# A change to a kernel

A Trainium2 kernel in raw Bass. Each change is traced through the code before it is run; then its result is given, and at the end why.

## The inputs

From the reference program:

~~~python
kernel_name = 'mk_gps_d2_gnn_r16_a80ff8'
~~~

The reference program's inputs, by name, type and shape:

~~~text
x: float32 [6250, 256]
src: int32 [100000]
dst: int32 [100000]
edge_weight: float32 [100000]
L0_gnn_w1: float32 [256, 256]
L0_gnn_gamma1: float32 [256]
L0_gnn_beta1: float32 [256]
L0_gnn_w2: float32 [256, 256]
L0_gnn_eps_weight: float32 [1]
L0_gnn_gamma_h: float32 [256]
L0_gnn_beta_h: float32 [256]
L0_mix_wq: float32 [256, 256]
L0_mix_bq: float32 [256]
L0_mix_wk: float32 [256, 256]
L0_mix_bk: float32 [256]
L0_mix_wv: float32 [256, 256]
L0_mix_bv: float32 [256]
L0_mix_wo: float32 [256, 256]
L0_mix_bo: float32 [256]
L0_ffn_router_w: float32 [32, 256]
L0_ffn_router_b: float32 [32]
L0_ffn_W1: float32 [32, 256, 64]
L0_ffn_b1: float32 [32, 64]
L0_ffn_W2: float32 [32, 64, 256]
L0_ffn_b2: float32 [32, 256]
L1_gnn_W1: float32 [256, 256]
L1_gnn_b1: float32 [256]
L1_gnn_W2: float32 [256, 256]
L1_gnn_b2: float32 [256]
L1_mix_W_qk: float32 [2, 256, 256]
L1_mix_b_qk: float32 [2, 256]
L1_mix_W_v: float32 [256, 256]
L1_mix_b_v: float32 [256]
L1_mix_gamma: float32 [256]
L1_mix_beta: float32 [256]
L1_ffn_W_fx: float32 [256, 512]
L1_ffn_b_fx: float32 [512]
L1_ffn_W_x: float32 [256, 512]
L1_ffn_b_x: float32 [512]
L1_ffn_W_slice: float32 [64, 64]
L1_ffn_b_slice: float32 [64]
L1_ffn_W_q: float32 [64, 64]
L1_ffn_W_k: float32 [64, 64]
L1_ffn_W_v: float32 [64, 64]
L1_ffn_W_out: float32 [512, 256]
L1_ffn_b_out: float32 [256]
L1_ffn_temperature: float32 [1, 8, 1, 1]
~~~

## The kernel

This version passes the check below. Parts that the changes do not touch are left out, as marked.

~~~python
from contextlib import ExitStack
import concourse.bass as bass
from concourse import mybir
F32 = mybir.dt.float32
I32 = mybir.dt.int32
BF16 = mybir.dt.bfloat16
ALU = mybir.AluOpType
ACT = mybir.ActivationFunctionType
AX = mybir.AxisListType
N, E, D = 6250, 100000, 256
P = 128
C = D // P
BODY = 2 * P
FULL = N // BODY
LAST = N - FULL * BODY
NTILE = 2 * FULL + 1
# ... lines 17 to 21 left out
WIN = 128
NW = (FULL + 1) * BODY
COLS = 512
NBLK = -(-N // COLS)
FAR = 65536.0
HEADS, EXPERTS, HID = 8, 32, 64
SLICES, SDIM = 64, 64
# ... lines 29 to 31 left out
def wait(eng, sem, value, gate=None):
    if isinstance(value, int):
        if value > 0:
            eng.wait_ge(sem, value)
        return
    eng.wait_ge(sem, value)
    if gate is not None:
        eng.sem_inc(gate, 1)
# ... lines 40 to 43 left out
def rows(ap, i, tiles, width=None):
# ... lines 45 to 62 left out
                def _(pool):
                    for s in self.sems:
                        pool.sem_clear(s)
        self.ctx.close()
    def sem(self, name):
        if name in POOL_DMA:
            return self.pool_dma(name)
        s = self.ctx.enter_context(self.nc.semaphore(name + self.tag))
        self.sems.append(s)
        return s
# ... lines 73 to 88 left out
        self.first, self.last = n == 0, n == FULL
        self.tiles = (LAST,) if self.last else (P, P)
        self.w, self.k, self.wt = self.tiles[0], len(self.tiles), sum(self.tiles)
def pipeline(eng, *steps):
    for p in range(FULL + 1 + max(lag for _, lag in steps)):
        for step, lag in steps:
            if 0 <= p - lag <= FULL:
                step(Unit(p - lag))
def free(eng, sem, u, step=1, gate=None):
    wait(eng, sem, (u.n - (SLOTS - 1)) * step, gate)
class Slots:
    def __init__(self, st, name, shape, dt=F32, dma=None):
# ... lines 101 to 105 left out
    def part(self, u):
        return self.buf[u.j][0:u.w, 0:u.k, :]
    def load(self, eng, u, src):
        eng.dma_start(self.part(u), rows(src, u.n, u.tiles)).then_inc(self.sem[u.j], 16)
    def store(self, eng, u, dst, width=None):
        eng.dma_start(rows(dst, u.n, u.tiles), self.part(u) if width is None else self.buf[u.j][0:u.w, 0:u.k, 0:width]).then_inc(self.sem[u.j], 16)
    def landed(self, eng, u, gate=None, of=1):
        wait(eng, self.sem[u.j], 16 * of * (u.r + 1), gate)
    def sent(self, eng, u, gate=None):
# ... lines 115 to 118 left out
class PipedNorm:
    def __init__(self, st, tag, src, width=D, dma="pool", xn=None):
# ... lines 121 to 128 left out
        self.gate = st.sem("norm_gate" + tag)
# ... lines 130 to 140 left out
    def root(self, pool, u, gate):
        wait(pool, self.ve_done, u.n + 1, gate)
        free(pool, self.xn_done, u, gate=gate)
# ... lines 144 to 172 left out
                def load(dst, src):
                    sp.dma_start(dst, src, allow_slow_non_contiguous=True).then_inc(wld, 16)
                    nload[0] += 1
# ... lines 176 to 314 left out
def stage_front(nc, kit, a, d):
    k = kit
    with Stage(nc, kit) as st:
# ... lines 318 to 323 left out
        one_done, turned, xnT_done, key_psum, z_done, e_done, kf_done, sum_done, gsp, gpool = (
            st.sem(n) for n in "one_done turned xnT_done key_psum z_done e_done kf_done sum_done gsp gpool".split())
        with nc.Block() as block:
            @block.sync
            def _(sp):
                def load(u):
                    free(sp, nm.xn_done, u, gate=gsp)
                    x.load(sp, u, a["x"])
                pipeline(sp, (load, 0))
            @block.gpsimd
            def _(pool):
                def store(u):
                    wait(pool, nm.xn_done, u.n + 1, gpool)
                    nm.xn.store(pool, u, d.xn, D)
                pipeline(pool, (lambda u: nm.root(pool, u, gpool), 0), (store, 1))
                nm.xn.all_sent(pool)
# ... lines 340 to 362 left out
            def _(act):
# ... lines 364 to 368 left out
                def exp(u):
# ... lines 370 to 375 left out
            def _(pe):
                pe.wait_ge(one_done, SLOTS)
                def turn(u):
                    wait(pe, nm.xn_done, u.n + 1)
                    wait(pe, xnT_done, u.n)
                    pe_turn(k, pe, k.bank[0], nm.xn[u], u.tiles, turned)
                def sums(u):
# ... lines 383 to 443 left out
def tile_rows(ap, i, w):
    return ap[bass.ds(i * P, w), :]
# ... lines 446 to 449 left out
class Side:
    XN = 3
    longest, follows = 1, False
    def __init__(self, st, a, d):
        self.st, self.k, self.a, self.d = st, st.kit, a, d
        self.xnT = st.sb("side_xnT", [P, C, P])
        self.loaded = [st.sem(f"side_loaded{j}") for j in range(self.XN)]
        self.turned, self.xnT_done = st.sem("side_turned"), st.sem("side_xnT_done")
        self.sp, self.act, self.dve, self.pe = (self.move, 0), {2: [(self.copy_xnT, 0)]}, {}, {0: [(self.turn, 0)]}
        self.make()
    def engine(self, sp=None, act=None, dve=None, pe=None):
        self.e_sp, self.e_act, self.e_dve, self.e_pe = sp, act, dve, pe
# ... lines 462 to 465 left out
    def turn(self, i, w):
        pe, k = self.e_pe, self.k
        self.has_loaded(pe, i)
        wait(pe, self.xnT_done, i)
        for c in range(C):
            ins = pe.transpose(k.bank[2][:, c * P:c * P + w], self.xn[self.slot(i)][0:w, c * P:(c + 1) * P], k.ident[0:w, 0:w])
        ins.then_inc(self.turned, 1)
    def copy_xnT(self, i, w):
        act = self.e_act
        wait(act, self.turned, i + 1)
        wait(act, self.xnT_read, i)
        act.activation(self.xnT[:, :, 0:w], chunks(self.k.bank[2])[:, :, 0:w], ACT.Copy).then_inc(self.xnT_done, 1)
    def sp_end(self, sp):
        pass
class LinearAttention(Side):
    def make(self):
        st = self.st
# ... lines 483 to 492 left out
        (self.q_psum, self.e_done, self.q_done, self.nrm_psum, self.nr_done, self.qn_done, self.mix_psum,
         self.s_done, self.back, self.half, self.xm_done, self.sent) = (
            st.sem("side_" + n) for n in "q_psum e_done q_done nrm_psum nr_done qn_done mix_psum s_done back half xm_done sent".split())
# ... lines 496 to 500 left out
    def engine(self, sp=None, act=None, dve=None, pe=None):
# ... lines 502 to 504 left out
    def move(self, i, w):
        sp, d = self.e_sp, self.d
        wait(sp, self.xm_done, i - self.XN + 1)
        sp.dma_start(self.xn[self.slot(i)][0:w, :], tile_rows(d.xn, i, w)).then_inc(self.loaded[self.slot(i)], 16)
        sp.dma_start(self.x[self.slot(i)][0:w, :], tile_rows(self.a["x"], i, w)).then_inc(self.loaded[self.slot(i)], 16)
# ... lines 510 to 515 left out
    def send(self, i):
        sp, d, w = self.e_sp, self.d, width(i)
        sp.wait_ge(self.xm_done, i + 1)
        sp.dma_start(tile_rows(d.xm, i, w), self.xm[0:w, :]).then_inc(self.sent, 16)
# ... lines 520 to 532 left out
    def exp(self, i, w):
# ... lines 534 to 561 left out
    def mix(self, i, w):
# ... lines 563 to 576 left out
    def turn_back(self, i, w):
# ... lines 578 to 580 left out
        for c in range(C):
            ins = pe.transpose(k.bank[6][0:w, c * P:(c + 1) * P], self.s[:, c, 0:w], k.ident[:])
# ... lines 583 to 591 left out
class KeySums(Side):
    def make(self):
        st = self.st
        self.loads = 1
        self.xn = [st.sb(f"side_xn{j}", [P, D + 1]) for j in range(self.XN)]
        self.z = st.sb("side_z", [P, D])
        (self.k_psum, self.z_done, self.e_done, self.summed, self.one) = (st.sem("side_" + n) for n in "k_psum z_done e_done summed one".split())
        self.xnT_read = self.k_psum
        self.pe.update({4: [(self.keys, 0)], 6: [(self.sum, 1)]})
        self.act.update({13: [(self.exp, 0)]})
        self.dve.update({(1, "a"): [(self.add_bias, 0)]})
    def engine(self, sp=None, act=None, dve=None, pe=None):
# ... lines 604 to 607 left out
    def move(self, i, w):
        sp = self.e_sp
        wait(sp, self.summed, i - self.XN + 1)
        sp.dma_start(self.xn[self.slot(i)][0:w, 0:D], tile_rows(self.d.xn, i, w)).then_inc(self.loaded[self.slot(i)], 16)
    def keys(self, i, w):
        pe, k = self.e_pe, self.k
        wait(pe, self.xnT_done, i + 1)
        wait(pe, self.z_done, i)
        for c in range(C):
            ins = pe.matmul(k.bank[3][0:w, 0:D], self.xnT[:, c, 0:w], k.wkv1[:, c, 0:D], start=(c == 0), stop=(c == C - 1))
        ins.then_inc(self.k_psum, 1)
    def add_bias(self, i, w):
        dve, k = self.e_dve, self.k
        wait(dve, self.k_psum, i + 1)
        wait(dve, self.summed, i)
        dve.tensor_tensor(self.z[0:w, :], k.bank[3][0:w, 0:D], k.bkv1[0:w, 0:D], ALU.add).then_inc(self.z_done, 1)
    def exp(self, i, w):
        act = self.e_act
        wait(act, self.z_done, i + 1)
        act.activation(self.z[0:w, :], self.z[0:w, :], ACT.Exp).then_inc(self.e_done, 1)
    def sum(self, i, w):
        pe, k = self.e_pe, self.k
        if i == 0:
            pe.wait_ge(self.one, self.XN)
        wait(pe, self.e_done, i + 1)
        for c in range(C):
# ... lines 634 to 640 stand in the diff
        self.d = d
        self.xn = [st.sb(f"side_xn{j}", [P, D]) for j in range(self.XN)]
        self.x = [st.sb(f"side_x{j}", [P, D]) for j in range(self.XN)]
        self.loaded = [st.sem(f"side_loaded{j}") for j in range(self.XN)]
        self.xnT = k.ks[:]
        self.h = [chunks(k.wq0[:, c, :]) for c in range(C)]
# ... lines 647 to 664 stand in the diff
    def has_loaded(self, eng, i):
        eng.wait_ge(self.loaded[i % self.XN], 32 * (i // self.XN + 1))
    def x3(self, i, w):
        return self.k.accT[0:w, :, i * P:(i + 1) * P]
    def heads(self, t, w):
        return t[0:w, :].rearrange("p (h g) -> p h g", g=SLICES)
    def over(self, t, w):
        return t[0:w, :].rearrange("p (h a) -> p h a", a=1).to_broadcast([w, HEADS, SLICES])
    def move(self, i, w):
        sp, d, j = self.e_sp, self.d, i % self.XN
        wait(sp, self.x3_done, i - self.XN + 1)
        sp.dma_start(self.xn[j][0:w, :], tile_rows(d.xn, i, w)).then_inc(self.loaded[j], 16)
        sp.dma_start(self.x[j][0:w, :], tile_rows(d.x2, i, w)).then_inc(self.loaded[j], 16)
        if i >= self.SENT:
# ... lines 679 to 691 stand in the diff
        wait(dve, self.mixed, i - 1)
        dve.tensor_tensor(self.h[i % 2][:, :, 0:w], k.accT[:, :, at], over_halves(k.dinv[:, at], w), ALU.mult).then_inc(self.scaled, 1)
    def relu(self, i, w):
        act, k, h = self.e_act, self.k, self.h[i % 2]
        wait(act, self.scaled, i + 1)
        for c in range(C):
            ins = act.activation(h[:, c, 0:w], h[:, c, 0:w], ACT.Relu, bias=k.bg2c[:, c:c + 1])
        ins.then_inc(self.h_done, 1)
    def turn2(self, i, w):
        pe, k = self.e_pe, self.k
# ... lines 702 to 704 left out
        for c in range(C):
            ins = pe.transpose(k.bank[2][:, c * P:c * P + w], self.xn[i % self.XN][0:w, c * P:(c + 1) * P], k.ident[0:w, 0:w])
        ins.then_inc(self.turned2, 1)
    def copy_xnT2(self, i, w):
        act = self.e_act
        wait(act, self.turned2, i + 1)
        wait(act, self.mixed, i)
        act.activation(self.xnT[:, :, 0:w], chunks(self.k.bank[2])[:, :, 0:w], ACT.Copy).then_inc(self.xnT_done, 1)
    def mix(self, i, w):
        pe, k = self.e_pe, self.k
# ... lines 715 to 718 left out
        for c in range(C):
            ins = pe.matmul(k.bank[2][0:w, c * P:(c + 1) * P], self.h[i % 2][:, c, 0:w], k.ident[:], start=False, stop=(c == C - 1))
        ins.then_inc(self.mixed, 1)
    def combine(self, i, w):
        dve, k, j, x3 = self.e_dve, self.k, i % self.XN, self.x3(i, w)
# ... lines 724 to 735 left out
    def root(self, i, w):
        act, k = self.e_act, self.k
# ... lines 738 to 740 left out
    def normalise(self, i, w):
        dve, x3, xn3 = self.e_dve, self.x3(i, w), self.xn3[i % self.LG]
# ... lines 743 to 746 left out
        wait(dve, self.summed, i - self.LG + 1)
        dve.tensor_scalar(xn3[0:w, :].rearrange("p (c n) -> p c n", c=C), x3, self.mv[0:w, 0:1], self.rs[0:w, :], ALU.subtract, ALU.mult).then_inc(self.xn3_done, 1)
    def turn3(self, i, w):
        pe, k = self.e_pe, self.k
        wait(pe, self.xn3_done, i + 1)
        for c in range(C):
            ins = pe.transpose(k.bank[2][:, c * P:c * P + w], self.xn3[i % self.LG][0:w, c * P:(c + 1) * P], k.ident[0:w, 0:w])
        ins.then_inc(self.turned3, 1)
    def copy_xnT3(self, i, w):
        act = self.e_act
        wait(act, self.turned3, i + 1)
        wait(act, self.lg_psum, i - 1)
        act.activation(self.xnT3[i % 2][:, :, 0:w], chunks(self.k.bank[2])[:, :, 0:w], ACT.Copy).then_inc(self.xnT3_done, 1)
    def logits(self, i, w):
# ... lines 761 to 766 stand in the diff
    def below_max(self, i, w):
# ... lines 768 to 774 stand in the diff
        wait(dve, self.mx_done, i + 1)
        dve.tensor_tensor(self.heads(lg, w), self.heads(lg, w), self.over(mx, w), ALU.subtract).then_inc(self.sub_done, 1)
    def exp(self, i, w):
        act, lg = self.e_act, self.lg[i % self.LG]
        wait(act, self.sub_done, i + 1)
        act.activation(lg[0:w, :], lg[0:w, :], ACT.Exp).then_inc(self.e_done, 1)
    def weights(self, i, w):
        dve, lg = self.e_dve, self.lg[i % self.LG]
        wait(dve, self.e_done, i + 1)
        wait(dve, self.sw_done, i)
        dve.tensor_reduce(self.tot[0:w, :], self.heads(lg, w), AX.X, ALU.add).then_inc(self.tot_done, 1)
        wait(dve, self.tot_done, 2 * i + 1)
        dve.reciprocal(self.tot[0:w, :], self.tot[0:w, :]).then_inc(self.tot_done, 1)
        wait(dve, self.tot_done, 2 * i + 2)
        dve.tensor_tensor(self.heads(lg, w), self.heads(lg, w), self.over(self.tot, w), ALU.mult).then_inc(self.sw_done, 1)
    def sums(self, i, w):
        pe, k, lg = self.e_pe, self.k, self.lg[i % self.LG]
        wait(pe, self.sw_done, i + 1)
        last = i == NTILE - 1
        for q in range(HEADS * SLICES // P):
            sw = lg[0:w, q * P:(q + 1) * P]
# ... lines 796 to 801 stand in the diff
    GW = D + 1 if count else D
    SW = GW + 1 if count else D
    with Stage(nc, kit) as st:
        side = side_of(st, a, d)
        g = [st.sb(f"g{r}", [P, GT, GW]) for r in range(RING)]
        m = [st.sb(f"m{r}", [P, GT, P]) for r in range(ONEHOTS)]
        eq = [st.sb(f"eq{r}", [P, GT, P], BF16) for r in range(ONEHOTS)]
        s = [st.sb(f"s{h}", [P, SW]) for h in range(2)]
        drow = st.sb("drow", [P, P], I32)
# ... lines 811 to 813 left out
        eq_done, m_done, multiplied, copied, window_turned, acc_added, ones_set = (
            st.sem(n) for n in ("eq_done", "m_done", "multiplied", "copied", "window_turned", "acc_added", "ones_set"))
        blank, cleared, row_loaded, dup_done, idx_done, weighted, row_done, scattered, at_loaded, at_turned = (
            st.sem(n) for n in ("blank", "cleared", "row_loaded", "dup_done", "idx_done", "weighted", "row_done", "scattered", "at_loaded", "at_turned"))
        gsp, gact, gpool, fetched = st.sem("gsp"), st.sem("gact"), st.sem("gpool"), st.pool_dma("fetched")
# ... lines 819 to 833 left out
        def main_act(act):
            def copy(n):
                wait(act, multiplied, n + 1)
                wait(act, window_turned, n - 1)
                act.activation(s[n % 2][:], k.bank[n % 2][:, 0:SW], ACT.Copy).then_inc(copied, 1)
            for i in range(ROUNDS):
                for slot in range(2 * GT):
                    if slot == 1 and 0 < i <= NB:
                        copy(2 * i - 1)
                    if slot == 9 and i < NB:
                        copy(2 * i)
                    at_step(side.act, slot, i)
        def main_dve(dve):
            def prepare(n):
# ... lines 848 to 852 left out
                dve.tensor_tensor(eq[r][:], k.iota[:].rearrange("p (a n) -> p a n", a=1).to_broadcast([P, GT, P]),
                                  k.rel_f[:, e].rearrange("p (u a) -> p u a", a=1).to_broadcast([P, GT, P]), ALU.is_equal).then_inc(eq_done, 1)
                wait(dve, eq_done, n + 1)
                dve.tensor_tensor(m[r][:], eq[r][:], k.ew_f[:, e].rearrange("p (u a) -> p u a", a=1).to_broadcast([P, GT, P]), ALU.mult).then_inc(m_done, 1)
            def finish(n):
# ... lines 858 to 863 left out
                at = k.accT[:, :, bass.ds(base, WIN)]
                dve.tensor_tensor(at, chunks(k.bank[7]), at, ALU.add).then_inc(acc_added, 1)
# ... lines 866 to 880 left out
        def main_pe(pe):
            def turn_window(n):
                wait(pe, copied, n + 1)
# ... lines 884 to 889 left out
            def tile(n, u):
                r, o, b = n % RING, n % ONEHOTS, k.bank[n % 2]
                if u == 0:
                    wait(pe, m_done, n + 1)
                    wait(pe, copied, n - 1)
# ... lines 895 to 925 left out
        def general_sp(sp):
# ... lines 927 to 929 left out
            def body(t):
                wait(sp, m_done, t, gsp)
                wait(sp, dup_done, 2 * t, gsp)
# ... lines 933 to 935 left out
            def back(t):
                wait(sp, acc_added, t, gsp)
                sp.dma_start(gw, tile_rows(d.acc, t, P)).then_inc(at_loaded, 16)
            tiles_of_nodes(sp, back)
        def general_pool(pool):
            pool.wait_ge(cleared, 16 * NTILE)
            def body(t):
                wait(pool, idx_done, t + 1, gpool)
                wait(pool, weighted, t, gpool)
                pool.indirect_dma_start(gx, None, table, bass.IndirectOffsetOnAxis(ap=gidx[:], axis=0)).then_inc(fetched, 16)
                wait(pool, row_done, t + 1, gpool)
                wait(pool, scattered, 16 * t, gpool)
                pool.indirect_dma_start(d.acc, bass.IndirectOffsetOnAxis(ap=sidx[:], axis=0), r, None,
                                        bounds_check=N - 1, oob_is_err=False, compute_op=ALU.add).then_inc(scattered, 16)
            tiles_of_edges(pool, body)
            pool.wait_ge(scattered, 16 * NET)
        def general_act(act):
            def body(t):
# ... lines 954 to 957 left out
                act.activation(gw[:, D + 1:AW], k.ones[:, 0:1], ACT.Copy).then_inc(weighted, 1)
            tiles_of_edges(act, body)
        def general_dve(dve):
# ... lines 961 to 980 left out
            def back(t):
# ... lines 982 to 986 left out
                at = k.accT[:, :, bass.ds(t * P, w)]
# ... lines 988 to 1022 left out
            def _(sp):
                side.engine(sp=sp)
                def general(eng):
                    general_sp(eng)
                    main_sp(eng)
                either(sp, main_sp, general)
                side.sp_end(sp)
            @block.gpsimd
            def _(pool):
                either(pool, main_pool, general_pool)
            @block.scalar
            def _(act):
                side.engine(act=act)
                def general(eng):
                    general_act(eng)
                    sides(side.act)
                either(act, main_act, general)
            @block.vector
            def _(dve):
                side.engine(dve=dve)
                either(dve, main_dve, general_dve)
            @block.tensor
            def _(pe):
                side.engine(pe=pe)
                either(pe, main_pe, general_pe)
# ... lines 1048 to 1066 left out
        def _(act):
            act.wait_ge(s1, 1)
            act.activation(sd[:], mv[:, :, 1], ACT.Sqrt, bias=kit.eps[:]).then_inc(s2, 1)
def block_of(i):
    at = i * COLS
    return at, min(COLS, N - at)
def stage_gnn_first(nc, kit, a, d):
    k = kit
    with Stage(nc, kit) as st:
# ... lines 1076 to 1090 left out
        with nc.Block() as block:
# ... lines 1092 to 1095 left out
                def load(dst, src):
                    sp.dma_start(dst, src, allow_slow_non_contiguous=True).then_inc(wld, 16)
                    nload[0] += 1
# ... lines 1099 to 1129 left out
            def _(pe):
                for i in range(NBLK):
                    at, w = block_of(i)
# ... lines 1133 to 1159 left out
            def _(act):
                for i in range(NBLK):
                    at, w = block_of(i)
# ... lines 1163 to 1175 left out
            def _(dve):
                for i in range(NBLK):
                    at, w = block_of(i)
# ... lines 1179 to 1193 left out
                    if 0 <= h < HEADS:
                        at = slice(h * SLICES, (h + 1) * SLICES)
# ... lines 1196 to 1219 left out
def stage_gnn_second(nc, kit, a, d):
    k = kit
    with Stage(nc, kit) as st:
# ... lines 1223 to 1227 left out
        with nc.Block() as block:
            @block.sync
            def _(sp):
                for i in range(NBLK):
                    at, w = block_of(i)
                    wait(sp, kept, i - 1)
                    sp.dma_start(nb[i % 2][:, 0:w], bcast_rows(d.deg[1, at:at + w], w)).then_inc(n_loaded[i % 2], 16)
                    if i == 1:
                        sp.dma_start(k.dinv[:, 0:N], bcast_rows(d.deg[0, 0:N], N)).then_inc(spread, 16)
                sp.wait_ge(spread, 16)
            @block.scalar
            def _(act):
                for i in range(NBLK):
                    at, w = block_of(i)
                    wait(act, u_done, i - 1)
                    for c in range(C):
                        ins = act.activation(hT[i % 2][:, c, 0:w], k.accT[:, c, at:at + w], ACT.Relu, bias=k.t1[:, c:c + 1], scale=k.s1[:, c:c + 1])
                    ins.then_inc(h_done, 1)
            @block.vector
            def _(dve):
                for i in range(NBLK + 1):
                    if i < NBLK:
                        at, w = block_of(i)
# ... lines 1251 to 1255 left out
                    if i > 0:
                        at, w = block_of(i - 1)
# ... lines 1258 to 1262 left out
            def _(pe):
                for i in range(NBLK):
                    at, w = block_of(i)
                    wait(pe, h_done, i + 1)
                    wait(pe, kept, i - 1)
                    for o in range(C):
                        for c in range(C):
                            ins = pe.matmul(k.bank[2 * (i % 2) + o][:, 0:w], k.w2T[:, c, o * P:(o + 1) * P], hT[i % 2][:, c, 0:w], start=(c == 0), stop=(c == C - 1))
                    ins.then_inc(u_done, 1)
        coefficients(nc, st, kit, stats, k.ghc, k.behc, k.s2, k.t2, "2")
class Kept:
# ... lines 1274 to 1277 left out
    def part(self, u):
        return self.view(u)[0:u.w, 0:u.k, :]
def own_rows(k):
    return Kept(lambda u: k.accT[:, :, u.n * BODY:(u.n + 1) * BODY])
def stage_route(nc, kit, a, d):
    k = kit
    LASTT = NTILE - 1
    PART = 13
    with Stage(nc, kit) as st:
# ... lines 1287 to 1292 left out
        r_done, back, x1_done, turned, xnT_done, lg_psum, lg_done, blanked = (
            st.sem(n) for n in "r_done back x1_done turned xnT_done lg_psum lg_done blanked".split())
        gpool = st.sem("gpool")
        with nc.Block() as block:
            @block.sync
            def _(sp):
                def load(u):
                    free(sp, x1_done, u)
                    xm.load(sp, u, d.xm)
                def store(u):
                    wait(sp, x1_done, u.n + 1)
                    x1.store(sp, u, d.x1)
                pipeline(sp, (load, 0), (store, 2))
                x1.all_sent(sp)
            @block.gpsimd
            def _(pool):
                pipeline(pool, (lambda u: nm.root(pool, u, gpool), 1))
            @block.scalar
            def _(act):
                def relu(u):
# ... lines 1313 to 1322 left out
            def _(dve):
# ... lines 1324 to 1332 left out
                def logits(u):
# ... lines 1334 to 1339 left out
            def _(pe):
# ... lines 1341 to 1347 left out
                def turn(u):
                    wait(pe, nm.xn_done, u.n + 1)
                    wait(pe, xnT_done, u.n - 1)
                    pe_turn(k, pe, k.bank[u.n % 2], nm.xn[u], u.tiles, turned)
# ... lines 1352 to 1368 left out
        before = st.sb("before", [P, EXPERTS])
# ... lines 1370 to 1380 left out
        with nc.Block() as block:
            @block.tensor
            def _(pe):
                pe.wait_ge(s1, 6)
                for b, (t, n) in enumerate(cuts):
                    ins = pe.matmul(k.bank[b][:, 0:n * EXPERTS], k.ones[:], flat(one)[:, t * EXPERTS:(t + n) * EXPERTS], start=True, stop=True)
                ins.then_inc(counted, 1)
                for b, (t, n) in enumerate(cuts):
                    ins = pe.matmul(k.bank[4 + b][:, 0:n * EXPERTS], k.upper[:], flat(one)[:, t * EXPERTS:(t + n) * EXPERTS], start=True, stop=True)
                ins.then_inc(placed, 1)
            @block.vector
            def _(dve):
# ... lines 1393 to 1411 left out
                last = run[:, :, LASTT]
# ... lines 1413 to 1431 left out
                for h in range(2):
                    at = slice(h * half, (h + 1) * half)
# ... lines 1434 to 1438 left out
            def _(pool):
                pool.wait_ge(slot_done, 1)
                for t in range(NTILE):
                    w = width(t)
                    pool.indirect_dma_start(d.xs, bass.IndirectOffsetOnAxis(ap=k.slot_i[0:w, t:t + 1], axis=0), k.accT[0:w, t % 2, t // 2 * BODY:(t // 2 + 1) * BODY], None).then_inc(sent, 16)
                pool.wait_ge(sent, 16 * NTILE)
def stage_experts(nc, kit, a, d):
    k = kit
    DEEP = 4
    with Stage(nc, kit) as st:
# ... lines 1449 to 1458 left out
        ones_set, turned, xT_done, hid, h_done, out_psum, y_done = (st.sem(n) for n in "ones_set turned xT_done hid h_done out_psum y_done".split())
        def tiles(eng, *steps):
# ... lines 1461 to 1464 left out
        with nc.Block() as block:
# ... lines 1466 to 1479 left out
            def _(pe):
                pe.wait_ge(ones_set, 2)
                def turn(t):
                    r, j = t % DEEP, t % 2
                    wait(pe, x_loaded[r], 16 * (t // DEEP + 1))
                    wait(pe, xT_done, t - 1)
                    for c in range(C):
                        ins = pe.transpose(k.bank[j][:, c * P:(c + 1) * P], xt[r][:, c::C], k.ident[:])
                    ins.then_inc(turned, 1)
# ... lines 1489 to 1503 left out
            def _(dve):
                for j in range(2):
                    dve.memset(hT[j][HID:HID + 1, :], 1.0).then_inc(ones_set, 1)
                def copy_xT(t):
                    wait(dve, turned, t + 1)
                    wait(dve, hid, t - 1)
                    dve.tensor_copy(xT[t % 2][:], chunks(k.bank[t % 2])).then_inc(xT_done, 1)
                tiles(dve, (copy_xT, 0))
# ... lines 1512 to 1525 left out
            def _(pool):
                def send(t):
                    wait(pool, y_done, t + 1)
                    pool.dma_start(d.ys[t * P:(t + 1) * P, :], y[t % DEEP][:]).then_inc(sent[t % DEEP], 16)
                tiles(pool, (send, 0))
                for j in range(DEEP):
                    pool.wait_ge(sent[j], 16 * (SORTED // DEEP))
def stage_second_front(nc, kit, a, d):
    k = kit
    with Stage(nc, kit) as st:
# ... lines 1536 to 1542 left out
        x2_done, turned, xnT_done, t_psum, t_done, t_turned, own_done, key_psum, max_done, gsp, gpool, gact, gdve = (
            st.sem(n) for n in "x2_done turned xnT_done t_psum t_done t_turned own_done key_psum max_done gsp gpool gact gdve".split())
        with nc.Block() as block:
            @block.sync
            def _(sp):
                def load(u):
                    free(sp, x2_done, u, gate=gsp)
                    x1.load(sp, u, d.x1)
# ... lines 1551 to 1560 left out
            def _(pool):
                def gather(u):
                    free(pool, x2_done, u, gate=gpool)
                    for j, w in enumerate(u.tiles):
                        pool.indirect_dma_start(y[j][u][0:w, :], None, d.ys, bass.IndirectOffsetOnAxis(ap=k.slot_i[0:w, 2 * u.n + j:2 * u.n + j + 1], axis=0)).then_inc(y[j].sem[u.j], 16)
                def store(u):
                    wait(pool, t_done, u.n + 1, gpool)
                    t.store(pool, u, d.t1)
                pipeline(pool, (gather, 0), (lambda u: nm.root(pool, u, gpool), 1), (store, 3))
                t.all_sent(pool)
# ... lines 1571 to 1608 left out
            def _(pe):
                def turn(u):
                    wait(pe, nm.xn_done, u.n + 1)
                    wait(pe, xnT_done, u.n)
                    pe_turn(k, pe, k.bank[0], nm.xn[u], u.tiles, turned)
# ... lines 1614 to 1646 left out
            def _(pe):
                pe.wait_ge(s1, 3)
                for c in range(C):
                    ins = pe.matmul(k.bank[0][:, c * P:(c + 1) * P], mb[:, c, :], k.ident[:], start=True, stop=True)
                ins.then_inc(s2, 1)
# ... lines 1652 to 1698 left out
            def _(act):
                act.wait_ge(s1, 11)
                act.activation(sd[:], mv[:, :, 1], ACT.Sqrt, bias=k.eps[:]).then_inc(s2, 1)
# ... lines 1702 to 1720 left out
def stage_conv_between(nc, kit, a, d):
    k = kit
    with Stage(nc, kit) as st:
# ... lines 1724 to 1726 left out
        scaled, hT_done, t_psum, t_done, t_turned, own_done, gsp, gact = (st.sem(n) for n in "scaled hT_done t_psum t_done t_turned own_done gsp gact".split())
        with nc.Block() as block:
            @block.vector
            def _(dve):
                def scale(u):
                    free(dve, hT_done, u)
                    dve.tensor_tensor(u_[u][:, :, 0:u.wt], k.accT[:, :, bass.ds(u.n * BODY, u.wt)], over_halves(k.dinv[:, bass.ds(u.n * BODY, u.wt)], u.wt), ALU.mult).then_inc(scaled, 1)
                def own(u):
                    wait(dve, t_turned, u.n + 1)
                    dve.tensor_copy(k.accT[:, :, bass.ds(u.n * BODY, u.wt)], halves(k.bank[3][:])[:, :, 0:u.wt]).then_inc(own_done, 1)
                pipeline(dve, (scale, 0), (own, 2))
            @block.scalar
            def _(act):
                def relu(u):
# ... lines 1741 to 1754 left out
            def _(pe):
                def product(u):
                    wait(pe, hT_done, u.n + 1)
                    free(pe, t_done, u)
                    for j, w in enumerate(u.tiles):
                        for c in range(C):
                            ins = pe.matmul(k.bank[u.j][0:w, j * D:(j + 1) * D], hT[u][:, c, j * P:j * P + w], k.wg2[:, c, :], start=(c == 0), stop=(c == C - 1))
                    ins.then_inc(t_psum, 1)
                def turn_t(u):
                    wait(pe, t_done, u.n + 1)
                    wait(pe, own_done, u.n)
                    pe_turn(k, pe, k.bank[3], t[u], u.tiles, t_turned)
                pipeline(pe, (product, 0), (turn_t, 2))
            @block.sync
            def _(sp):
                def store(u):
                    wait(sp, t_done, u.n + 1, gsp)
                    t.store(sp, u, d.t2)
                pipeline(sp, (store, 0))
                t.all_sent(sp)
def stage_heads(nc, kit, a, d):
    k = kit
    HS = HEADS * SLICES
    NC4 = HS // P
    with Stage(nc, kit) as st:
# ... lines 1780 to 1783 left out
        with nc.Block() as block:
            @block.vector
            def _(dve):
                for c in range(NC4):
                    dve.tensor_copy(Tt[:, c, 0:D], k.bank[3 + c // 2][:, c % 2 * D:(c % 2 + 1) * D])
                dve.tensor_copy(Tt[:, :, D], k.bank[5][:, 0:NC4]).then_inc(t_read, 1)
                dve.wait_ge(t_turned, 1)
                for c in range(C):
                    dve.tensor_copy(T[:, c, :], k.bank[c][:])
                dve.tensor_copy(norm[:], k.bank[2][0:1, :]).then_inc(t_out, 1)
            @block.tensor
            def _(pe):
                pe.wait_ge(t_read, 1)
                for c in range(NC4):
                    for o in range(C):
                        pe.transpose(k.bank[o][:, c * P:(c + 1) * P], Tt[:, c, o * P:(o + 1) * P], k.ident[:])
                    ins = pe.transpose(k.bank[2][0:1, c * P:(c + 1) * P], Tt[:, c, D:D + 1], k.ident[:])
                ins.then_inc(t_turned, 1)
        wide = [SLICES, HEADS, SDIM]
        tokT, qT, kT, vv, at, atT, oT, rn = (st.sb(n, wide) for n in "tokT qT kT vv at atT oT rn".split())
# ... lines 1804 to 1806 left out
        (raw_psum, tok_done, qkv_psum, qk_done, v_done, att_psum, max_done, sub_done, exp_done, tot_done,
         att_turned, atT_done, o_psum, oT_done, m_psum, m_done, moved) = (
            st.sem(n) for n in ("raw_psum tok_done qkv_psum qk_done v_done att_psum max_done sub_done exp_done tot_done "
# ... lines 1810 to 1815 left out
        with nc.Block() as block:
            @block.tensor
            def _(pe):
# ... lines 1819 to 1844 left out
                for j in range(2):
                    for q in range(HEADS // 2):
                        ins = pe.matmul(b[2 * (1 - j) + q // 2][0:SLICES, (q % 2) * D:(q % 2 + 1) * D], oT[:, 2 * q + 1 - j, :], k.wout[:, 2 * q + 1 - j, :], start=True, stop=True)
                    ins.then_inc(m_psum, 1)
            @block.vector
            def _(dve):
# ... lines 1851 to 1861 left out
                dve.tensor_tensor(at[:], by_head(b[5]), each(peak), ALU.subtract).then_inc(sub_done, 1)
                dve.wait_ge(exp_done, 1)
                dve.tensor_reduce(tot[:], at[:], AX.X, ALU.add).then_inc(tot_done, 1)
                dve.wait_ge(att_turned, 1)
                dve.tensor_copy(atT[:], by_head(b[6])).then_inc(atT_done, 1)
                dve.wait_ge(tot_done, 1)
                dve.reciprocal(tot[:], tot[:]).then_inc(tot_done, 1)
                dve.wait_ge(o_psum, 1)
                dve.tensor_copy(oT[:], by_head(b[7])).then_inc(oT_done, 1)
                dve.wait_ge(tot_done, 2)
                over = lambda q, j: tot[:, 4 * q + j:4 * q + j + 3:2].rearrange("p (h a) -> p h a", a=1).to_broadcast([SLICES, 2, D])
                for j, sem_at in ((1, 1), (0, 2)):
                    dve.wait_ge(m_psum, sem_at)
                    for q in range(2):
                        to = odd[:, 2 * q:2 * q + 2, :] if j else k.mout[0:SLICES, 2 * q:2 * q + 2, :]
                        ins = dve.tensor_tensor(to, b[2 * j + q][0:SLICES, :].rearrange("p (h n) -> p h n", h=2), over(q, j), ALU.mult)
                    ins.then_inc(m_done, 1)
            @block.scalar
            def _(act):
                act.wait_ge(qkv_psum, 2)
                act.activation(kT[:], by_head(b[3]), ACT.Copy).then_inc(qk_done, 1)
                act.wait_ge(qkv_psum, 3)
                act.activation(vv[:], by_head(b[4]), ACT.Copy).then_inc(v_done, 1)
                act.wait_ge(sub_done, 1)
                act.activation(at[:], at[:], ACT.Exp, scale=SDIM ** -0.5).then_inc(exp_done, 1)
            @block.sync
            def _(sp):
                sp.wait_ge(m_done, 1)
                sp.dma_start(k.mout[SLICES:2 * SLICES, :, :], odd[:]).then_inc(moved, 16)
                sp.wait_ge(moved, 16)
def stage_out(nc, kit, a, d, out):
    k = kit
# ... lines 1894 to 1963 stand in the diff
        k, d = Kit(), Kit()
        k.ctx, k.stages = ctx, 0
        def sb(name, shape, dt=F32):
            return ctx.enter_context(nc.sbuf_tensor(name, shape, dt))
        def dram(name, shape, dt=F32):
            return nc.dram_tensor("d_" + name, shape, dt).ap()
        k.bank = [ctx.enter_context(nc.psum_tensor(f"bank{b}", [P, 512], F32)) for b in range(8)]
        d.xn = dram("xn", [N, D])
        d.xm = dram("xm", [N, D])
        d.xs = dram("xs", [SORTED * P, D])
        d.ys = dram("ys", [SORTED * P, D])
        d.x1 = dram("x1", [N, D])
        d.t1 = dram("t1", [N, D])
# ... lines 1977 to 1983 stand in the diff
        k.tri = sb("tri", [P, P])
        k.hmask = sb("hmask", [P, P])
        k.ones = sb("ones", [P, P])
        k.iota_i = sb("iota_i", [P, P], I32)
        k.iota = sb("iota", [P, P])
        k.eps = sb("eps", [P, 1])
        k.mhalf = sb("mhalf", [P, 2])
        k.wq0 = sb("wq0", [P, C, D])
# ... lines 1992 to 2031 left out
        k.wkv1 = sb("wkv1", [P, C, 2 * D])
# ... lines 2033 to 2042 left out
        k.bout = sb("bout", [P, D])
# ... lines 2044 to 2059 left out
        k.mout = k.wkv1[:].rearrange("p c (h n) -> p (c h) n", n=D)
# ... lines 2061 to 2080 left out
~~~

## The check

Each version is built for the chip and then run in the instruction-level simulator with its race detector on. The run must end, and the outputs must be finite and agree with the reference within bounds. A version can fail by a data race, a semaphore race, a deadlock, NaN or inf, wrong values, a read of memory that it has not written, or a refusal by the build. The simulator fills memory that was never written with NaN and refuses most reads of bytes that still belong to an earlier tile. The race detector takes semaphore waits and drains, with what follows from them, as order. Queue order serves between TensorE's matmuls and transposes, except in the row-tile case below; on another engine it does not order a compute instruction's write after an earlier compute instruction's read, whatever the distance. It also counts as data races, when nothing orders them, two engines on one PSUM bank and 32-partition quadrant, reads included; two matmuls from different row tiles of one tiling mode into one bank and quadrant; and two Pool instructions in which different Q7 cores both read or both write the same 16 partitions, the cores being counted from each operand's start partition. A wait on an engine's compute instruction covers its earlier compute instructions. Most reads of SBUF or PSUM bytes last written under another tensor's name are refused, padding included.

## Change 1, to the kernel above

~~~diff
--- before.py
+++ after.py
@@ -634,7 +634,7 @@
             ins = pe.matmul(k.bank[4 + c][:, 0:D + 1], self.z[0:w, c * P:(c + 1) * P], self.xn[self.slot(i)][0:w, :], start=(i == 0), stop=(i == NTILE - 1))
         ins.then_inc(self.summed, 1)
 class Slices:
-    XN, LG, SENT = 4, 4, 6
+    XN, LG, SENT = 4, 4, 7
     longest, follows = 5, True
     def __init__(self, st, a, d):
         k = self.k = st.kit
@@ -647,18 +647,19 @@
         self.xn3 = [w[:, c, :] for w in (k.wg1, k.wg2) for c in range(C)]
         self.xnT3 = [chunks(k.m0[:, c, :]) for c in range(C)]
         self.lg = [st.sb(f"side_lg{j}", [P, HEADS * SLICES]) for j in range(self.LG)]
-        self.stored = [st.sem(f"side_stored{j}") for j in range(self.LG)]
+        self.swT = [k.wkv1[:, j, :].rearrange("p (q n) -> p q n", n=P) for j in range(2)]
+        self.stored = [st.sem(f"side_stored{j}") for j in range(2)]
         self.stat, self.mv, self.rs, self.sd = st.sb("side_stat", [P, C, 6]), st.sb("side_mv", [P, 2]), st.sb("side_rs", [P, 1]), st.sb("side_sd", [P, 1])
         self.mx = [st.sb(f"side_mx{j}", [P, HEADS]) for j in range(2)]
         self.tot = st.sb("side_tot", [P, HEADS])
         (self.scaled, self.h_done, self.turned2, self.xnT_done, self.mixed, self.x3_half, self.x3_done, self.stat_done, self.mv_done, self.sd_done, self.rs_done,
          self.xn3_done, self.turned3, self.xnT3_done, self.lg_psum, self.lg_done, self.mx_done, self.sub_done, self.e_done,
-         self.tot_done, self.sw_done, self.summed) = (
+         self.tot_done, self.sw_done, self.summed, self.sw_turned, self.swT_done) = (
             st.sem("side_" + n) for n in ("scaled h_done turned2 xnT_done mixed x3_half x3_done stat_done mv_done sd_done rs_done "
                                           "xn3_done turned3 xnT3_done lg_psum lg_done mx_done sub_done e_done "
-                                          "tot_done sw_done summed").split())
-        self.pe = {2: [(self.sums, 5)], 6: [(self.turn3, 3)], 9: [(self.turn2, 2)], 11: [(self.logits, 3)], 13: [(self.mix, 2)]}
-        self.act = {0: [(self.root, 3)], 5: [(self.exp, 4)], 6: [(self.relu, 2)], 7: [(self.copy_xnT3, 3)], 10: [(self.copy_xnT2, 2)]}
+                                          "tot_done sw_done summed sw_turned swT_done").split())
+        self.pe = {2: [(self.sums, 5)], 4: [(self.turn_sw, 5)], 6: [(self.turn3, 3)], 9: [(self.turn2, 2)], 11: [(self.logits, 3)], 13: [(self.mix, 2)]}
+        self.act = {0: [(self.root, 3)], 5: [(self.copy_swT, 5), (self.exp, 4)], 6: [(self.relu, 2)], 7: [(self.copy_xnT3, 3)], 10: [(self.copy_xnT2, 2)]}
         self.dve = {(0, "a"): [(self.below_max, 4), (self.combine, 3)], (0, "b"): [(self.normalise, 3), (self.scale, 2)], (1, "b"): [(self.weights, 4)]}
     def engine(self, sp=None, act=None, dve=None, pe=None):
         self.e_sp, self.e_act, self.e_dve, self.e_pe = sp, act, dve, pe
@@ -679,13 +680,13 @@
             self.send(i - self.SENT)
     def send(self, i):
         sp, w = self.e_sp, width(i)
-        sp.wait_ge(self.sw_done, i + 1)
-        sp.dma_start(tile_rows(self.d.sw, i, w), self.lg[i % self.LG][0:w, :]).then_inc(self.stored[i % self.LG], 16)
+        sp.wait_ge(self.swT_done, i + 1)
+        sp.dma_start(self.d.swT[i * P:(i + 1) * P, :].rearrange("p (q n) -> p q n", n=P)[:, :, 0:w], self.swT[i % 2][:, :, 0:w]).then_inc(self.stored[i % 2], 16)
     def sp_end(self, sp):
         for i in range(NTILE - self.SENT, NTILE):
             self.send(i)
-        for j in range(self.LG):
-            sp.wait_ge(self.stored[j], 16 * ((NTILE - 1 - j) // self.LG + 1))
+        for j in range(2):
+            sp.wait_ge(self.stored[j], 16 * ((NTILE - 1 - j) // 2 + 1))
     def scale(self, i, w):
         dve, k = self.e_dve, self.k
         at = slice(i * P, i * P + w)
@@ -761,6 +762,7 @@
         pe, k = self.e_pe, self.k
         wait(pe, self.xnT3_done, i + 1)
         wait(pe, self.lg_done, i)
+        wait(pe, self.swT_done, i - 1)
         for c in range(C):
             ins = pe.matmul(k.bank[6][0:w, :], self.xnT3[i % 2][:, c, 0:w], k.wxs[:, c, :], start=(c == 0), stop=(c == C - 1))
         ins.then_inc(self.lg_psum, 1)
@@ -768,7 +770,7 @@
         dve, k, lg, mx = self.e_dve, self.k, self.lg[i % self.LG], self.mx[i % 2]
         wait(dve, self.lg_psum, i + 1)
         wait(dve, self.summed, i - self.LG + 1)
-        wait(dve, self.stored[i % self.LG], 16 * (i // self.LG))
+        wait(dve, self.sw_turned, i - self.LG + 1)
         dve.tensor_tensor(lg[0:w, :], k.bank[6][0:w, :], k.bxs[0:w, :], ALU.add).then_inc(self.lg_done, 1)
         wait(dve, self.lg_done, i + 1)
         dve.tensor_reduce(mx[0:w, :], self.heads(lg, w), AX.X, ALU.max).then_inc(self.mx_done, 1)
@@ -796,6 +798,18 @@
             pe.matmul(k.bank[3 + q // 2][:, q % 2 * D:(q % 2 + 1) * D], sw, self.xn3[i % self.LG][0:w, :], start=(i == 0 and q % 2 == 0), stop=last and q % 2 == 1)
             ins = pe.matmul(k.bank[5][:, q:q + 1], sw, k.ones[0:w, 0:1], start=(i == 0 and q == 0), stop=last and q == HEADS * SLICES // P - 1)
         ins.then_inc(self.summed, 1)
+    def turn_sw(self, i, w):
+        pe, k, lg = self.e_pe, self.k, self.lg[i % self.LG]
+        wait(pe, self.sw_done, i + 1)
+        wait(pe, self.lg_done, min(i + 2, NTILE))
+        for q in range(HEADS * SLICES // P):
+            ins = pe.transpose(k.bank[6][:, q * P:q * P + w], lg[0:w, q * P:(q + 1) * P], k.ident[0:w, 0:w])
+        ins.then_inc(self.sw_turned, 1)
+    def copy_swT(self, i, w):
+        act = self.e_act
+        wait(act, self.sw_turned, i + 1)
+        wait(act, self.stored[i % 2], 16 * (i // 2))
+        act.activation(self.swT[i % 2][:, :, 0:w], self.k.bank[6][:].rearrange("p (q n) -> p q n", n=P)[:, :, 0:w], ACT.Copy).then_inc(self.swT_done, 1)
 def stage_aggregate(nc, kit, a, d, table, side_of, count=False):
     k = kit
     RING, ONEHOTS = 4, 3
@@ -1894,70 +1908,48 @@
     HS = HEADS * SLICES
     NC4 = HS // P
     with Stage(nc, kit) as st:
-        sw = Slots(st, "sw", [P, 2, HS], dma="sp")
-        swT = Slots(st, "swT", [P, 2, NC4, P])
+        swT = Slots(st, "swT", [P, 2, HS], dma="sp")
         y = Slots(st, "y", [P, 2, D], dma="pool")
-        turned, copied, swT_done, y_psum, a_done, y_done, gsp, gpool = (st.sem(n) for n in "turned copied swT_done y_psum a_done y_done gsp gpool".split())
-        four = lambda bank: bank[:].rearrange("p (c n) -> p c n", c=NC4)
+        y_psum, a_done, y_done, gpool = (st.sem(n) for n in "y_psum a_done y_done gpool".split())
         with nc.Block() as block:
             @block.sync
             def _(sp):
                 def load(u):
-                    free(sp, turned, u, gate=gsp)
-                    sw.load(sp, u, d.sw)
+                    free(sp, y_psum, u)
+                    at, n = 2 * u.n * P, u.k
+                    sp.dma_start(swT[u][:, 0:n, :], d.swT[at:at + n * P, :].rearrange("(j p) n -> p j n", p=P)).then_inc(swT.sem[u.j], 16)
                 pipeline(sp, (load, 0))
             @block.gpsimd
             def _(pool):
                 def store(u):
                     wait(pool, y_done, u.n + 1, gpool)
                     y.store(pool, u, out)
-                pipeline(pool, (store, 1))
+                pipeline(pool, (store, 0))
                 y.all_sent(pool)
-            @block.scalar
-            def _(act):
-                def copy(u):
-                    wait(act, turned, u.n + 1)
-                    free(act, y_psum, u)
-                    act.activation(swT[u][:, 0, :, 0:u.w], four(k.bank[0])[:, :, 0:u.w], ACT.Copy).then_inc(swT_done, 1)
-                pipeline(act, (copy, 0))
             @block.vector
             def _(dve):
-                def copy(u):
-                    if u.k == 2:
-                        wait(dve, turned, u.n + 1)
-                        free(dve, y_psum, u)
-                        dve.tensor_copy(swT[u][:, 1, :, :], four(k.bank[1])).then_inc(copied, 1)
                 def add(u):
                     wait(dve, y_psum, u.n + 1)
                     y.sent(dve, u)
-                    for j, w in enumerate(u.tiles):
-                        ins = dve.tensor_tensor(y[u][0:w, j, :], k.bank[2 + j][0:w, 0:D], k.bout[0:w, :], ALU.add)
-                    ins.then_inc(a_done, 1)
+                    b = k.bank[4 + u.n % 4]
+                    dve.tensor_tensor(y.part(u), b[0:u.w, 0:u.k * D].rearrange("p (j d) -> p j d", d=D),
+                                      k.bout[0:u.w, :].rearrange("p (a d) -> p a d", a=1).to_broadcast([u.w, u.k, D]), ALU.add).then_inc(a_done, 1)
                     wait(dve, a_done, u.n + 1)
                     for j, w in enumerate(u.tiles):
                         t = 2 * u.n + j
                         ins = dve.tensor_tensor(chunks(y[u][:, j, :])[0:w, :, :], chunks(y[u][:, j, :])[0:w, :, :], k.accT[0:w, :, t * P:(t + 1) * P], ALU.add)
                     ins.then_inc(y_done, 1)
-                pipeline(dve, (copy, 0), (add, 1))
+                pipeline(dve, (add, 0))
             @block.tensor
             def _(pe):
-                def turn(u):
-                    sw.landed(pe, u)
-                    wait(pe, swT_done, u.n)
-                    wait(pe, copied, u.n)
+                def product(u):
+                    swT.landed(pe, u)
+                    wait(pe, a_done, u.n - 3)
                     for j, w in enumerate(u.tiles):
                         for c in range(NC4):
-                            ins = pe.transpose(k.bank[j][:, c * P:c * P + w], sw[u][0:w, j, c * P:(c + 1) * P], k.ident[0:w, 0:w])
-                    ins.then_inc(turned, 1)
-                def product(u):
-                    wait(pe, swT_done, u.n + 1)
-                    wait(pe, copied, min(u.n + 1, FULL) if isinstance(u.n, int) else u.n + 1)
-                    wait(pe, a_done, u.n)
-                    for j, w in enumerate(u.tiles):
-                        for c in range(NC4):
-                            ins = pe.matmul(k.bank[2 + j][0:w, 0:D], swT[u][:, j, c, 0:w], k.mout[:, c, :], start=(c == 0), stop=(c == NC4 - 1))
+                            ins = pe.matmul(k.bank[4 + u.n % 4][0:w, j * D:(j + 1) * D], swT[u][:, j, c * P:c * P + w], k.mout[:, c, :], start=(c == 0), stop=(c == NC4 - 1))
                     ins.then_inc(y_psum, 1)
-                pipeline(pe, (turn, 0), (product, 1))
+                pipeline(pe, (product, 0))
 def build(nc, a, out):
     HS = HEADS * SLICES
     with ExitStack() as ctx:
@@ -1977,7 +1969,7 @@
         d.t2 = dram("t2", [N, D])
         d.x2 = dram("x2", [N, D])
         d.dst = dram("dst", [NG * GE], I32)
-        d.sw = dram("sw", [N, HS], F32)
+        d.swT = dram("swT", [NTILE * P, HS], F32)
         d.deg = dram("deg", [2, NTILE * P])
         d.acc = dram("acc", [NTILE * P, AW], F32)
         k.ident = sb("ident", [P, P])
~~~

### Trace

1. The diff, hunk by hunk.
 - `SENT` goes from 6 to 7; `LG` stays 4.
 - `Slices.__init__`: `self.swT`, two views of `k.wkv1`; `stored` shrinks from four to two; `sw_turned` and `swT_done` are new; PE slot 4 gets `turn_sw` and ACT slot 5 gets `copy_swT` before `exp`.
 - `send` and `sp_end`: the store goes from `self.swT[i % 2]` to `d.swT`.
 - `logits`: adds a wait on `swT_done`.
 - `below_max`: waits on `sw_turned` in place of `stored`.
 - New `turn_sw` (PE, bank 6) and `copy_swT` (ACT, bank 6 to `swT`).
 - `stage_out`: loads `d.swT`; no transposes or copies; banks 4 to 7; one wide add.
 - DRAM: `d.sw` [N, 512] becomes `d.swT` [NTILE * P, 512].

2. Sizes. FULL = 24, LAST = 6250 - 6144 = 106, NTILE = 49. Tile 48 has w = 106. `k.wkv1` is [P, 2, 512], so `self.swT[j]` is [128, 4, 128] fp32, 2 KiB per partition. `k.mout` is a view of the same tensor, written in `stage_heads`. Does the new use destroy `mout`? `stage_heads` takes its sums from banks 3 to 5, which `sums` fills in this aggregate, so it runs later and writes `mout` after the `swT` stores; `sp_end` waits for those. Whether a left-out line still needs the old weights cannot be told. The printed reader, `KeySums.keys`, is another side.

3. Bank 6 between `logits` and `turn_sw`. In round r PE runs `sums(r-5)`, `turn_sw(r-5)`, then `logits(r-3)`. For i = 10: `turn_sw(10)` waits `lg_done` 12, so `below_max(11)` has read the bank. `logits(12)`, later in round 15, waits `swT_done` 11, which is `copy_swT(10)`. Both engines' reads are ordered before the next write. At i = 0, `lg_done` 2 covers tile 1.

4. The tail is different: `turn_sw(48)` waits `lg_done` min(50, 49) = 49, and no `logits(49)` exists. What orders it after `copy_swT(47)`? It waits `sw_done` 49; `weights(48)` waited `e_done` 49; `exp(48)` sits behind `copy_swT(47)` on ACT in round 52. A wait on an engine's compute instruction covers its earlier compute instructions, so the chain closes this.

5. The `lg` ring. `below_max(i)` overwrites slot i % 4 after `summed` i - 3 and `sw_turned` i - 3. For i = 4 both are 1, so both readers of tile 0 are done. The DMA no longer reads `lg`, so the removed `stored` wait has nothing left to guard.

6. The `swT` ring and its semaphores. `copy_swT(2)` waits `stored[0]` 16, the store of tile 0. `send(2)` waits `swT_done` 3, so store 2 cannot start before copy 2 saw store 0 land; increments of different stores are not mixed. At the end `stored[0]` reaches 16 * 25 (tiles 0, 2, ..., 48) and `stored[1]` 16 * 24; the formulas give (48) // 2 + 1 = 25 and 47 // 2 + 1 = 24.

7. Is there a cycle? `copy_swT(10)` in round 15 needs store 8, which `move(15)` issues after `x3_done` 12 and `swT_done` 9. Those come from rounds 14 and 13. The final in-loop send is 48 - 7 = 41, and `sp_end` sends 42 to 48. `copy_swT(44)` needs send 42, which waits only for copy 42. The new PE wait at slot 4 needs the first item of DVE's (0, "a"); that item needs `logits` of the previous round, and `summed` and `sw_turned` of earlier rounds. The DVE lines ahead of it and the PE lines placing `turn_window` are left out, so nothing more is claimed there.

8. Operands. `turn_sw` transposes `lg[0:w, 128 columns]` to 128 partitions by w columns of fp32; four blocks fill bank 6's 512 columns. PE writes PSUM and ACT reads it to SBUF, both legal. `logits` has start at c = 0 and stale bits are cleared across the bank, as the Trainium skill's page "PSUM — Partial Sum Buffer" states for `first_mm`.

9. `stage_out` PSUM. `product(n)` uses bank 4 + n % 4 and waits `a_done` n - 3, so product 4 waits 1, the read of bank 4 by add 0. Two groups share the bank: j = 0 finishes before j = 1 starts, and clearing bits does not clear data, so columns 0:256 survive. The add reads one PSUM input, [w, k, 256], with a matching broadcast of `bout`. `free(sp, y_psum, u)` guards the `swT` slot against its only reader, PE. `y.sent` guards `y` before the add.

10. Layout of `d.swT`. The store puts partition p, block q, node n at row i * 128 + p, column q * 128 + n. The load gives `swT[u][p, j, q * 128 + n]`; the matmul's `c * P:c * P + w` slice is the w nodes with contraction over p, against `mout[:, c, :]`. The values agree for full tiles.

11. The last tile's bytes. Store 48 is `self.d.swT[i * P:(i + 1) * P, :]...[:, :, 0:w]` with w = 106: rows 6144 to 6271, columns 0:106, 128:234, 256:362, 384:490. Who writes columns 106:128, 234:256, 362:384 and 490:512 of those rows? No printed store names them, and `d.swT` is a fresh DRAM tensor introduced by the diff.

12. Who reads them? In `load`, u.n = 24 gives at = 6144, n = u.k = 1, and the source `d.swT[6144:6272, :]` is all 512 columns. The DMA reads 128 rows by 88 never-written columns. The matmul later takes only 106 columns per block, so the bytes do not reach the output; the read itself occurs on every schedule. The check counts a read of memory that was not written. The old load used `rows(src...)` over N rows, each wholly stored, so this read is new.

13. Weighing. Bank 6, the rings, the counts and the new products close. The certain fault is the load of tile 48's unwritten padding columns in `stage_out`. It would be caught as an unwritten read; if DRAM reads were let through, the NaNs would stay unused and the version would likely pass. The forecast is a refusal at that load.

Verdict before the run: it reads memory that it has not written, or goes out of bounds (chance of passing: 32 in 100).

### Result

The version produced NaN or inf.

~~~text
NonfiniteError: d_swT has 11264 nan elements, 17.1875%
~~~

## Trying a fix

Steps 11 and 12 found this fault. `d_swT` is the DRAM tensor read by `load` in `stage_out`; 128 rows by four gaps of 22 columns make the 11264 nan elements, out of 128 * 512 = 65536 for tile 48, which is 17.1875%.

~~~diff
--- before.py
+++ after.py
@@ -1918,5 +1918,9 @@
                     free(sp, y_psum, u)
                     at, n = 2 * u.n * P, u.k
-                    sp.dma_start(swT[u][:, 0:n, :], d.swT[at:at + n * P, :].rearrange("(j p) n -> p j n", p=P)).then_inc(swT.sem[u.j], 16)
+                    if u.last:
+                        sp.dma_start(swT[u][:, 0, :].rearrange("p (q n) -> p q n", n=P)[:, :, 0:u.w],
+                                     d.swT[at:at + P, :].rearrange("p (q n) -> p q n", n=P)[:, :, 0:u.w]).then_inc(swT.sem[u.j], 16)
+                    else:
+                        sp.dma_start(swT[u][:, 0:n, :], d.swT[at:at + n * P, :].rearrange("(j p) n -> p j n", p=P)).then_inc(swT.sem[u.j], 16)
                 pipeline(sp, (load, 0))
             @block.gpsimd
~~~

The last load now names exactly the 106 columns per block that store 48 writes, and `product` reads exactly those from the slot. One DMA and one increment of 16 per unit remain, so `landed` keeps its counts. The load has the same three-dimensional shape as the store. The remaining risk is a fault in the new products, the wide add or the reuse of `wkv1` that the first message hid; it looks small. Chance of passing: 85 in 100.

The patched version passed the check.

The run confirms that the last load's columns were the only thing the check objected to; the patched version was not run on a chip. The patch cures the fault: the last load names just the bytes that store 48 writes, and full units load as before. It adds no wait and gives up none of the change. The alternative, storing defined values into the padding of `d.swT`, would only add bytes that no instruction needs.

## Why change 1 failed

The check's rule decides it: memory never written is filled with NaN, and a DMA that reads it fails even where no later instruction uses the bytes. On a chip (not run) change 1's load would move stale, unused bytes, so by the code only the checker objects. The passing kernel loaded `d.sw`, sized [N, HS], in units of its real rows, so it had no padding to read.

The trace in hindsight. The cause was reached, and steps 11 and 12 decided it. Step 13 and the verdict missed only the form of the report: they expected an unwritten-read refusal, and the run ended in a `NonfiniteError`. Step 13's remark that the version would likely pass if DRAM reads were let through is conditional; the run does not test it, and the code agrees that no output uses those bytes. The patched version keeps the bank 6 hand-over, both rings and the `stage_out` products unchanged, which supports steps 3 to 6 and 9. Steps 2 and 7 left open other readers of `k.wkv1` and the order around the new PE wait, both resting on left-out lines; the pass settles those in the simulator.

To carry over. When a change pads a DRAM scratch tensor to whole tiles, compare the columns stored for the short last tile with the columns its load reads; padding that was never written still fails this check once a DMA reads it, even where no later instruction uses it.
